# Phase 1 square scratch widened to one slot per token tile; the Wo matrix staged for the gate fold and loaded again for routing

A Trainium2 kernel in raw Bass, reviewed for correctness before it was run.

## The reference

~~~python
import numpy as np
import jax
import jax.numpy as jnp
def _softmax(x, axis=-1):
    return jax.nn.softmax(x, axis=axis)
def _gelu(x):
    return jax.nn.gelu(x, approximate=True)
def _silu(x):
    return jax.nn.silu(x)
def _sigmoid(x):
    return jax.nn.sigmoid(x)
def _layernorm(x, axis=-1, eps=1e-05):
    m = jnp.mean(x, axis=axis, keepdims=True)
    v = jnp.var(x, axis=axis, keepdims=True)
    return (x - m) / jnp.sqrt(v + eps)
def _scatter_add(tgt, idx, src, axis=0):
    return tgt.at[idx].add(src)
def _segment_sum(src, seg, n):
    return jax.ops.segment_sum(src, seg, n)
kernel_name = 'mk_prb_d1_jaxref_r4_2c641e'
def setup_inputs(seed: int=0):
    np.random.seed(seed)
    _w = jnp.asarray
    def _L0_attn_setup():
        import jax, jax.numpy as jnp
        import numpy as np
        D_MODEL = 256
        N_HEADS = 16
        D_K = D_MODEL // N_HEADS
        BASE = 10000.0
        def _rope(x):
            S = x.shape[1]
            freqs = BASE ** (-(jnp.arange(0, D_K, 2, dtype=jnp.float32) / D_MODEL))
            angles = jnp.arange(S, dtype=jnp.float32)[:, None] * freqs[None, :]
            cos = jnp.cos(angles)[None, :, None, :]
            sin = jnp.sin(angles)[None, :, None, :]
            xe, xo = (x[..., 0::2], x[..., 1::2])
            x1 = xe * cos - xo * sin
            x2 = xe * sin + xo * cos
            return jnp.stack([x1, x2], axis=-1).reshape(x.shape)
        key = jax.random.key(seed)
        ks = jax.random.split(key, 7)
        B, S = (4, 1024)
        scale = 1.0 / np.sqrt(D_MODEL)
        return {'x': jax.random.normal(ks[0], (B, S, D_MODEL), jnp.float32), 'Wq': jax.random.normal(ks[1], (D_MODEL, D_MODEL), jnp.float32) * scale, 'bq': jnp.zeros((D_MODEL,), jnp.float32), 'Wk': jax.random.normal(ks[2], (D_MODEL, D_MODEL), jnp.float32) * scale, 'bk': jnp.zeros((D_MODEL,), jnp.float32), 'Wv': jax.random.normal(ks[3], (D_MODEL, D_MODEL), jnp.float32) * scale, 'bv': jnp.zeros((D_MODEL,), jnp.float32)}
    _L0_attn_in = _L0_attn_setup()
    def _L0_ffn_setup():
        import jax, jax.numpy as jnp
        import numpy as np
        EMB = 256
        HEADS = 16
        SEQ = 512
        LATENT = 128
        N_EXP = 8
        TOP_K = 2
        EXP_DIM = 512
        BATCH = 2
        EPS = 1e-06
        def _rmsnorm(x, g):
            return x * jax.lax.rsqrt(jnp.mean(x * x, axis=-1, keepdims=True) + EPS) * g
        def _mla(h, Wq, Wdkv, Wuk, Wuv, Wo):
            B, S, D = h.shape
            hd = D // HEADS
            q = (h @ Wq).reshape(B, S, HEADS, hd)
            c = h @ Wdkv
            k = (c @ Wuk).reshape(B, S, HEADS, hd)
            v = (c @ Wuv).reshape(B, S, HEADS, hd)
            scores = jnp.einsum('bqhd,bkhd->bhqk', q, k) / jnp.sqrt(jnp.asarray(hd, h.dtype))
            causal = jnp.tril(jnp.ones((S, S), bool))
            scores = jnp.where(causal, scores, jnp.asarray(-1000000000.0, h.dtype))
            a = jax.nn.softmax(scores, axis=-1)
            out = jnp.einsum('bhqk,bkhd->bqhd', a, v).reshape(B, S, D)
            return out @ Wo
        def _moe(h, gate_w, w1, w2):
            B, S, D = h.shape
            t = h.reshape(B * S, D)
            logits = t @ gate_w
            top_v, top_i = jax.lax.top_k(logits, TOP_K)
            gates = jax.nn.softmax(top_v, axis=-1)
            T = t.shape[0]
            combine = jnp.zeros((T, N_EXP), t.dtype).at[jnp.arange(T)[:, None], top_i].add(gates)
            hid = jax.nn.silu(jnp.einsum('td,edh->teh', t, w1))
            ye = jnp.einsum('teh,ehd->ted', hid, w2)
            out = jnp.einsum('te,ted->td', combine, ye)
            return out.reshape(B, S, D)
        key = jax.random.key(seed)
        ks = jax.random.split(key, 12)
        s = 0.02
        return {'x': jax.random.normal(ks[0], (BATCH, SEQ, EMB), jnp.float32), 'g1': jnp.ones((EMB,), jnp.float32), 'Wq': jax.random.normal(ks[1], (EMB, EMB), jnp.float32) * s, 'Wdkv': jax.random.normal(ks[2], (EMB, LATENT), jnp.float32) * s, 'Wuk': jax.random.normal(ks[3], (LATENT, EMB), jnp.float32) * s, 'Wuv': jax.random.normal(ks[4], (LATENT, EMB), jnp.float32) * s, 'Wo': jax.random.normal(ks[5], (EMB, EMB), jnp.float32) * s, 'g2': jnp.ones((EMB,), jnp.float32), 'gate_w': jax.random.normal(ks[6], (EMB, N_EXP), jnp.float32) * s, 'w1': jax.random.normal(ks[7], (N_EXP, EMB, EXP_DIM), jnp.float32) * s, 'w2': jax.random.normal(ks[8], (N_EXP, EXP_DIM, EMB), jnp.float32) * s}
    _L0_ffn_in = _L0_ffn_setup()
    _d = {'L0_attn_x': _L0_attn_in['x'], 'L0_attn_Wq': _L0_attn_in['Wq'], 'L0_attn_bq': _L0_attn_in['bq'], 'L0_attn_Wk': _L0_attn_in['Wk'], 'L0_attn_bk': _L0_attn_in['bk'], 'L0_attn_Wv': _L0_attn_in['Wv'], 'L0_attn_bv': _L0_attn_in['bv'], 'L0_ffn_g1': _L0_ffn_in['g1'], 'L0_ffn_Wq': _L0_ffn_in['Wq'], 'L0_ffn_Wdkv': _L0_ffn_in['Wdkv'], 'L0_ffn_Wuk': _L0_ffn_in['Wuk'], 'L0_ffn_Wuv': _L0_ffn_in['Wuv'], 'L0_ffn_Wo': _L0_ffn_in['Wo'], 'L0_ffn_g2': _L0_ffn_in['g2'], 'L0_ffn_gate_w': _L0_ffn_in['gate_w'], 'L0_ffn_w1': _L0_ffn_in['w1'], 'L0_ffn_w2': _L0_ffn_in['w2']}
    _x0 = _d['L0_attn_x']
    _d['L0_attn_x'] = jax.random.normal(jax.random.fold_in(jax.random.key(seed), 1), (4, 2048, 256), dtype=_x0.dtype)
    del _x0
    return _d
def reference(L0_attn_x, L0_attn_Wq, L0_attn_bq, L0_attn_Wk, L0_attn_bk, L0_attn_Wv, L0_attn_bv, L0_ffn_g1, L0_ffn_Wq, L0_ffn_Wdkv, L0_ffn_Wuk, L0_ffn_Wuv, L0_ffn_Wo, L0_ffn_g2, L0_ffn_gate_w, L0_ffn_w1, L0_ffn_w2):
    def _L0_attn_ref(x, Wq, bq, Wk, bk, Wv, bv):
        import jax, jax.numpy as jnp
        import numpy as np
        D_MODEL = 256
        N_HEADS = 16
        D_K = D_MODEL // N_HEADS
        BASE = 10000.0
        def _rope(x):
            S = x.shape[1]
            freqs = BASE ** (-(jnp.arange(0, D_K, 2, dtype=jnp.float32) / D_MODEL))
            angles = jnp.arange(S, dtype=jnp.float32)[:, None] * freqs[None, :]
            cos = jnp.cos(angles)[None, :, None, :]
            sin = jnp.sin(angles)[None, :, None, :]
            xe, xo = (x[..., 0::2], x[..., 1::2])
            x1 = xe * cos - xo * sin
            x2 = xe * sin + xo * cos
            return jnp.stack([x1, x2], axis=-1).reshape(x.shape)
        B, S, D = x.shape
        Q = (x @ Wq + bq).reshape(B, S, N_HEADS, D_K)
        K = (x @ Wk + bk).reshape(B, S, N_HEADS, D_K)
        V = (x @ Wv + bv).reshape(B, S, N_HEADS, D_K)
        Q = _rope(Q)
        K = _rope(K)
        score = jnp.einsum('bsid,bsjd->bsij', Q, K) / jnp.sqrt(jnp.float32(D_K))
        attn = jax.nn.softmax(score, axis=-1)
        out = jnp.einsum('bsij,bsjd->bsid', attn, V)
        return out.reshape(B, S, D)
    def _L0_ffn_ref(x, g1, Wq, Wdkv, Wuk, Wuv, Wo, g2, gate_w, w1, w2):
        import jax, jax.numpy as jnp
        import numpy as np
        EMB = 256
        HEADS = 16
        SEQ = 512
        LATENT = 128
        N_EXP = 8
        TOP_K = 2
        EXP_DIM = 512
        BATCH = 2
        EPS = 1e-06
        def _rmsnorm(x, g):
            return x * jax.lax.rsqrt(jnp.mean(x * x, axis=-1, keepdims=True) + EPS) * g
        def _mla(h, Wq, Wdkv, Wuk, Wuv, Wo):
            B, S, D = h.shape
            hd = D // HEADS
            q = (h @ Wq).reshape(B, S, HEADS, hd)
            c = h @ Wdkv
            k = (c @ Wuk).reshape(B, S, HEADS, hd)
            v = (c @ Wuv).reshape(B, S, HEADS, hd)
            scores = jnp.einsum('bqhd,bkhd->bhqk', q, k) / jnp.sqrt(jnp.asarray(hd, h.dtype))
            causal = jnp.tril(jnp.ones((S, S), bool))
            scores = jnp.where(causal, scores, jnp.asarray(-1000000000.0, h.dtype))
            a = jax.nn.softmax(scores, axis=-1)
            out = jnp.einsum('bhqk,bkhd->bqhd', a, v).reshape(B, S, D)
            return out @ Wo
        def _moe(h, gate_w, w1, w2):
            B, S, D = h.shape
            t = h.reshape(B * S, D)
            logits = t @ gate_w
            top_v, top_i = jax.lax.top_k(logits, TOP_K)
            gates = jax.nn.softmax(top_v, axis=-1)
            T = t.shape[0]
            combine = jnp.zeros((T, N_EXP), t.dtype).at[jnp.arange(T)[:, None], top_i].add(gates)
            hid = jax.nn.silu(jnp.einsum('td,edh->teh', t, w1))
            ye = jnp.einsum('teh,ehd->ted', hid, w2)
            out = jnp.einsum('te,ted->td', combine, ye)
            return out.reshape(B, S, D)
        x = x + _mla(_rmsnorm(x, g1), Wq, Wdkv, Wuk, Wuv, Wo)
        x = x + _moe(_rmsnorm(x, g2), gate_w, w1, w2)
        return x
    x = L0_attn_x
    xn = _layernorm(x, axis=-1)
    x = x + _L0_attn_ref(xn, L0_attn_Wq, L0_attn_bq, L0_attn_Wk, L0_attn_bk, L0_attn_Wv, L0_attn_bv) + _L0_ffn_ref(xn, L0_ffn_g1, L0_ffn_Wq, L0_ffn_Wdkv, L0_ffn_Wuk, L0_ffn_Wuv, L0_ffn_Wo, L0_ffn_g2, L0_ffn_gate_w, L0_ffn_w1, L0_ffn_w2)
    return x
_drawn_inputs = setup_inputs
def setup_inputs(seed=0):
    import zlib
    import numpy as np
    out = dict(_drawn_inputs(seed))
    spreads = {'L0_attn_bq': (0.0, 2.0),
     'L0_attn_bk': (0.0, 2.0),
     'L0_attn_bv': (0.0, 2.0),
     'L0_ffn_g1': (1.0, 0.6),
     'L0_ffn_g2': (1.0, 0.6)}
    factors = {'L0_ffn_Wq': 8.0,
     'L0_ffn_Wdkv': 8.0,
     'L0_ffn_Wuk': 8.0,
     'L0_ffn_Wuv': 8.0,
     'L0_ffn_Wo': 8.0,
     'L0_attn_Wq': 2.96,
     'L0_attn_Wk': 2.903,
     'L0_ffn_gate_w': 8.0,
     'L0_ffn_w1': 8.0,
     'L0_ffn_w2': 8.0}
    for name, (base, spread) in spreads.items():
        noise = np.random.default_rng([zlib.crc32(name.encode()), seed]).standard_normal(out[name].shape)
        drawn = base * np.exp(spread * noise) if base else spread * noise
        out[name] = jnp.asarray(drawn.astype(out[name].dtype))
    for name, factor in factors.items():
        out[name] = (out[name] * factor).astype(out[name].dtype)
    return out
~~~

## The kernel before

This version failed with a data race:

~~~text
RaceCondition: Single-core race (core 0)
WRITE(p1_sq) without proper synchronization with prior op WRITE(p1_sq) which is Activation instruction #1, but this WRITE is only synchronized with Activation instructions through #0.
Prior Instruction I-2179 : ACT Activation wait:S[p1_mean_done]>=0 out=[dt.float32@p1_sq_set:[[512, 128], [1, 256]], dt.float32@p1_ss_set:[[4, 128], [1, 1]]] in=[dt.float32@p1_xn_set:[[2048, 128], [1, 256]], 0, 1, 0] func=ActivationFunctionType.Square 
Current Instruction I-2181 : ACT Activation out=[dt.float32@p1_sq_set:[[512, 128], [1, 256]], dt.float32@p1_ss_set+2:[[4, 128], [1, 1]]] in=[dt.float32@p1_xn_set+512:[[2048, 128], [1, 256]], 0, 1, 0] func=ActivationFunctionType.Square 
~~~

Parts that the change does not touch are left out, as marked.

~~~python
from contextlib import ExitStack
import concourse.bass as bass
from concourse import mybir
F32 = mybir.dt.float32
BF16 = mybir.dt.bfloat16
U32 = mybir.dt.uint32
ALU = mybir.AluOpType
ACT = mybir.ActivationFunctionType
AX_X = mybir.AxisListType.X
P = 128
B, S, D = 4, 2048, 256
T = B * S
H, DH = 16, 16
L = 128
E, F = 8, 512
KD = D // P
CT = 512
TT = CT // P
NC = S // CT
HG = 4
NG = H // HG
VW = 32
EPS_LN, EPS_RMS = 1e-5, 1e-6
KT = S // P
BIG = 1e30
Q_PART = (0, 0, 1, 1, 0, 2)
K_PART = (0, 1, 0, 1, 2, 0)
PAIR = HG // 2
HALF = 4 * DH
ROWS = P
NEG = 2 * DH
PASS_ROWS = (HALF, NEG + 2)
SUMS = DH + 1
HEAD_PIECES = [(i, pc, min(CT, (i + 1) * P - pc * CT)) for i in range(KT) for pc in range(i // TT + 1)]
def together(width):
    return PAIR if PAIR * width <= CT else 1
PAIRS = [(h, together(width), (i, pc, width)) for i, pc, width in HEAD_PIECES for h in range(0, PAIR, together(width))]
N_PAIR = len(PAIRS)
N_LOAD = 16 * (4 * len(Q_PART) + 2)
N_STORE_O = 16 * HG
SUMS_LANDED = 16 * HG
INVERTED = SUMS_LANDED + 1
INVERSE_STORED = INVERTED + 16
RAW_LANDED = 16 * 2 * HG
DIVIDED = RAW_LANDED + 1
QUOTIENT_STORED = DIVIDED + 16
SHARED = {}
HEAD_BLOCKS = 2 * B * NG
UNITS = HEAD_BLOCKS // 2
# ... lines 50 to 54 left out
N_PART = 4 * len(Q_PART) + 2
# ... lines 56 to 120 left out
def phase1_project(nc, apart, x_v, w, xn_v, qk_parts, v_dram, head_qkv, qk_heads, v_units, units):
    q6, k6, _ = units[0]
    with ExitStack() as ctx:
        sb = lambda name, shape, dt=F32: ctx.enter_context(nc.sbuf_tensor(name, shape, dt))
        sem = lambda name: ctx.enter_context(nc.semaphore(name))
        bank = lambda name: ctx.enter_context(nc.psum_tensor(name, [P, CT], F32))
        shared = SHARED["stack"] = ExitStack()
        keep = lambda name, shape, dt=F32: shared.enter_context(nc.sbuf_tensor(name, shape, dt, side="right"))
        v_rows = rows_of(v_units)
        ident = keep("ident", [P, P])
        ident_b = keep("ident_b", [P, P], BF16)
        mask_q = keep("mask_q", [P, 3, P], BF16)
        mask_k = keep("mask_k", [P, 3, P], BF16)
        ones = keep("ones", [2, CT], BF16)
        SHARED["consts"] = (ident, ident_b, mask_q, mask_k, ones)
        SHARED["chunks"] = (x_v, xn_v, w)
        wo = keep("wo", [P, KD, D + E])
        gate_x = keep("gate_x", [P, B * NC * TT, E])
        SHARED["routing"] = (wo, gate_x)
        wq = sb("p1_wq", [P, KD, D])
        wdkv = sb("p1_wdkv", [P, KD, L])
        wuk = sb("p1_wuk", [P, D])
        wuv = sb("p1_wuv", [P, D])
        g1 = sb("p1_g1", [P, KD])
        half = sb("p1_minus_half", [P, TT])
        plus_half = sb("p1_plus_half", [P, TT])
        wh = sb("p1_wh", [P, KD, 3 * D + E])
        g2 = sb("p1_g2", [P, KD])
# ... lines 149 to 151 left out
        rms = sb("p1_rms", [P, 2, TT])
        x = sb("p1_x", [P, 2, TT, D])
        xn = sb("p1_xn", [P, 2, TT, D])
        h = sb("p1_h", [P, TT, D])
        hT = sb("p1_hT", [P, 2, KD, CT])
        cT = sb("p1_cT", [P, CT])
        stats = sb("p1_stats", [P, TT, 6])
        mv = sb("p1_mv", [P, TT, 2])
        rstd = sb("p1_rstd", [P, TT])
        sq = sb("p1_sq", [P, 2, D])
        ss = sb("p1_ss", [P, TT])
        rrms = sb("p1_rrms", [P, TT])
        parts = sb("p1_parts", [P, 2, 4, 3, CT], BF16)
        rest = sb("p1_rest", [P, 4, CT])
        vx = sb("p1_vx", [P, 2, TT, H, VW])
        piece_max = sb("p1_piece_max", [P, HG, KT, NC])
        neg_max = sb("p1_neg_max", [P, P])
        neg_hi = sb("p1_neg_hi", [HG * KT, P], BF16)
        neg_lo = sb("p1_neg_lo", [HG * KT, P], BF16)
        t_ps = bank("p1_t")
        row_ps = [bank(f"p1_row{i}") for i in range(2)]
        qk_ps = [bank(f"p1_qk{j}") for j in range(2)]
        heads_ps = ctx.enter_context(nc.psum_tensor("p1_heads_ps", [P, 2 * CT], F32))
        cv_ps = bank("p1_cv")
        w_loaded = sem("p1_w_loaded")
        consts = sem("p1_consts")
        w_scaled = sem("p1_w_scaled")
        gate_steps = sem("p1_gate_steps")
        x_loaded = [sem(f"p1_x_loaded{s}") for s in range(2)]
        stats_done = sem("p1_stats_done")
        mv_done = sem("p1_mv_done")
        rstd_steps = sem("p1_rstd_steps")
        xn_done = sem("p1_xn_done")
        ss_done = sem("p1_ss_done")
        mean_done = sem("p1_mean_done")
        rrms_done = sem("p1_rrms_done")
        rms_done = sem("p1_rms_done")
        h_done = sem("p1_h_done")
# ... lines 190 to 213 left out
        QUIET = B // 2
# ... lines 215 to 221 left out
        SPOTS = 12
        WITH_PAIRS = NC * (B - QUIET) - 1
        def pairs_beside(n, spot):
            if not isinstance(n, int) or not NC * QUIET <= n < NC * QUIET + WITH_PAIRS:
                return range(0)
            j = n - NC * QUIET
            first, end = j * N_PAIR // WITH_PAIRS, (j + 1) * N_PAIR // WITH_PAIRS
            return range(first + spot * (end - first) // SPOTS, first + (spot + 1) * (end - first) // SPOTS)
        def uses(b, c):
            return (NC // 2) * b + c // 2
        @block.sync
        def _(sp):
            for c in range(2):
                sp.dma_start(x[:, c, :, :], x_v[0, c]).then_inc(x_loaded[c], 16)
            sp.dma_start(wq[:, :, :], w["ffn_Wq"].rearrange("(k p) n -> p k n", p=P)).then_inc(w_loaded, 16)
            sp.dma_start(wdkv[:, :, :], w["ffn_Wdkv"].rearrange("(k p) n -> p k n", p=P)).then_inc(w_loaded, 16)
            sp.dma_start(wuk[:, :], w["ffn_Wuk"]).then_inc(w_loaded, 16)
            sp.dma_start(wuv[:, :], w["ffn_Wuv"]).then_inc(w_loaded, 16)
            with nc.allow_non_contiguous_dma(reason="256 gains, once"):
                sp.dma_start(g1[:, :], w["ffn_g1"].rearrange("(k p) -> p k", p=P)).then_inc(w_loaded, 16)
                sp.dma_start(g2[:, :], w["ffn_g2"].rearrange("(k p) -> p k", p=P)).then_inc(w_loaded, 16)
            sp.dma_start(wh[:, :, 3 * D:], w["ffn_gate_w"].rearrange("(k p) n -> p k n", p=P)).then_inc(w_loaded, 16)
            sp.dma_start(wo[:, :, 0:D], w["ffn_Wo"].rearrange("(k p) n -> p k n", p=P)).then_inc(w_loaded, 16)
            for i, name in enumerate(("q", "k", "v")):
                sp.dma_start(wh[:, :, i * D:(i + 1) * D], w[f"attn_W{name}"].rearrange("(k p) n -> p k n", p=P)).then_inc(w_loaded, 16)
                sp.dma_start(bh[:, i, :], w[f"attn_b{name}"].partition_broadcast(P)).then_inc(w_loaded, 16)
            def store_xn(b, c, n):
                wait_apart(sp, xn_done, n + 1, apart)
                sp.dma_start(xn_v[b, c], xn[:, c % 2, :, :]).then_inc(xn_stored[c % 2], 16)
            def load_x(b, c):
                sp.dma_start(x[:, c % 2, :, :], x_v[b, c]).then_inc(x_loaded[c % 2], 16)
            def store_parts(b, c, n, j):
# ... lines 254 to 258 left out
            LOAD_SPOTS = 4
# ... lines 260 to 275 left out
            def body(b, c, n, follows):
# ... lines 277 to 283 left out
                    if c + 3 < NC:
                        load_x(b, c + 3)
                    elif b < B - 1:
                        load_x(b + 1, c + 3 - NC)
                store_parts(b, c, n, 2)
                load_beside(n, 2)
                store_parts(b, c, n, 3)
                load_beside(n, 3)
                if not follows:
                    wait_apart(sp, maxima_steps, 4, apart)
                    store_neg(sp, q6, neg_hi, neg_lo, maxima_stored)
                wait_apart(sp, heads_taken, TT * n + TT, apart)
                sp.dma_start(head_qkv[b, c], heads[:, s, :, :, :].rearrange("p t i d -> p t (i d)")).then_inc(heads_stored[s], 16)
                wait_apart(sp, vx_done, 2 * n + 2, apart)
                sp.dma_start(v_rows[b, c * CT:(c + 1) * CT, :].rearrange("(t p) x -> p t x", p=P),
                             vx[:, s, :, :, :].rearrange("p t h v -> p t (h v)")).then_inc(vx_stored[s], 16)
            for b in range(B):
                for c in range(NC):
                    if b == 0 and c == 1:
# ... lines 303 to 315 left out
        def _(pool):
            nc.gpsimd.memset(ident_b[:, :], 0.0)
            nc.gpsimd.memset(ident[:, :], 0.0).then_inc(consts, 1)
            nc.gpsimd.memset(half[:, :], -0.5)
            nc.gpsimd.memset(plus_half[:, :], 0.5).then_inc(consts, 1)
# ... lines 321 to 332 left out
            def inverse_rms(n, s):
                wait_apart(pool, ss_done, n + 1, apart)
                nc.gpsimd.tensor_scalar(meansq[:, :], ss[:, :], 1.0 / D, EPS_RMS, ALU.mult, ALU.add).then_inc(mean_done, 1)
                wait_apart(pool, mean_done, n + 1, apart)
                nc.gpsimd.tensor_tensor(rrms[:, :], meansq[:, :], half[:, :], ALU.pow).then_inc(rrms_done, 1)
# ... lines 338 to 365 left out
        def _(dve):
# ... lines 367 to 407 left out
            def split_maxima():
                dve.wait_ge(maxima_steps, 2)
                nc.vector.tensor_copy(neg_hi[:, :], t_ps[0:HG * KT, 0:P]).then_inc(maxima_steps, 1)
                dve.wait_ge(maxima_steps, 3)
                nc.vector.tensor_tensor(neg_lo[:, :], t_ps[0:HG * KT, 0:P], neg_hi[:, :], ALU.subtract).then_inc(maxima_steps, 1)
            def take_heads(n, s, u, t):
                dve.wait_ge(heads_done, TT * n + t + 1)
                if t == 0:
                    dve.wait_ge(rms_done, n + 1)
                    dve.wait_ge(heads_stored[s], 16 * u)
                nc.vector.scalar_tensor_tensor(heads[:, s, t, :, :].rearrange("p i d -> p (i d)"), heads_ps[:, 0:3 * D],
                                               rms[:, s, t:t + 1], bh[:, :, :].rearrange("p i d -> p (i d)"),
                                               ALU.mult, ALU.add)
                nc.vector.tensor_scalar(gate_x[:, bass.ds(n * TT + t, 1), :], heads_ps[:, 3 * D:3 * D + E].unsqueeze(1),
                                        rms[:, s, t:t + 1], None, ALU.mult).then_inc(heads_taken, 1)
            moments(0, 0, 0)
            normalise(0, 0, 0)
            dve.wait_ge(w_loaded, 16 * 14)
            for k in range(KD):
                last = nc.vector.tensor_scalar(wh[:, k, 3 * D:], wh[:, k, 3 * D:], g2[:, k:k + 1], None, ALU.mult)
            last.then_inc(gate_steps, 1)
            nc.vector.tensor_scalar(wh[:, :, 0:D], wh[:, :, 0:D], DH ** -0.5, None, ALU.mult)
            nc.vector.tensor_scalar(bh[:, 0, :], bh[:, 0, :], DH ** -0.5, None, ALU.mult)
            for k in range(KD):
                nc.vector.tensor_scalar(wq[:, k, :], wq[:, k, :], g1[:, k:k + 1], DH ** -0.5, ALU.mult, ALU.mult)
                last = nc.vector.tensor_scalar(wdkv[:, k, :], wdkv[:, k, :], g1[:, k:k + 1], None, ALU.mult)
            last.then_inc(w_scaled, 1)
# ... lines 435 to 465 left out
                take_heads(n, s, u, 3)
                reduce_pairs(n, 9)
                reduce_pairs(n, 10)
                reduce_pairs(n, 11)
            chunks(dve, body)
            dve.wait_ge(part2_done, 4 * B * NC)
            dve.wait_ge(gate_steps, 2)
            nc.vector.tensor_copy(rest[:, 0, :], t_ps[:, :]).then_inc(gate_steps, 1)
            dve.wait_ge(gate_steps, 4)
            nc.vector.tensor_copy(wo[:, :, D:], cv_ps[:, 0:KD * E].rearrange("p (k e) -> p k e", e=E)).then_inc(gate_steps, 1)
        @block.scalar
        def _(act):
            def squares(n, s):
                act.wait_ge(xn_done, n + 1)
                act.wait_ge(mean_done, n)
                for t in range(TT):
                    last = nc.scalar.activation(sq[:, t % 2, :], xn[:, s, t, :], ACT.Square, accum_out=ss[:, t:t + 1])
                last.then_inc(ss_done, 1)
            def part0(b, c, n, s, j):
                act.wait_ge(qk_done, 4 * n + j + 1)
                act.wait_ge(parts_stored[s], 64 * uses(b, c))
                nc.scalar.copy(parts[:, s, j, 0, :], qk_ps[j % 2][:, :]).then_inc(part0_done, 1)
            def copy_hT(n, s, k):
                act.wait_ge(t_done, KD * n + k + 1)
                nc.scalar.copy(hT[:, s, k, :], t_ps[:, :]).then_inc(hT_done, 1)
            act.wait_ge(consts, 5)
            squares(0, 0)
            for k in range(KD):
                copy_hT(0, 0, k)
            def body(b, c, n, follows):
# ... lines 496 to 501 left out
                act.wait_ge(v_done, 2 * n)
                nc.scalar.copy(cT[:, :], cv_ps[:, :]).then_inc(cT_done, 1)
                part0(b, c, n, s, 2)
                part0(b, c, n, s, 3)
                act.wait_ge(vx_stored[s], 16 * uses(b, c))
                for i in range(2):
# ... lines 508 to 511 left out
                    nc.scalar.copy(vx[:, s, 2 * i:2 * i + 2, :, 0:DH],
                                   cv_ps[:, :].rearrange("p (t h d) -> p t h d", t=2, h=H)).then_inc(vx_done, 1)
            chunks(act, body)
        @block.tensor
        def _(pe):
# ... lines 517 to 530 left out
            def turn_maxima():
                pe.wait_ge(hT_done, KD * B * NC)
                pe.wait_ge(maxima_steps, 1)
                nc.tensor.transpose(t_ps[:, 0:P], neg_max[:, :], ident[:, :]).then_inc(maxima_steps, 1)
            def values(n, i):
                pe.wait_ge(vx_done, 2 * n + i)
# ... lines 537 to 592 left out
                head_rows(n, s, 3)
                score_pairs(n, 9)
                if follows:
                    transpose_h(n + 1, 1)
                score_pairs(n, 10)
                values(n, 1)
                score_pairs(n, 11)
            chunks(pe, body)
            pe.wait_ge(maxima_steps, 4)
            for j in range(KD):
                for i in range(KD):
                    last = nc.tensor.transpose(t_ps[:, j * D + i * P:j * D + (i + 1) * P], wo[:, i, j * P:(j + 1) * P], ident[:, :])
            last.then_inc(gate_steps, 1)
            pe.wait_ge(gate_steps, 3)
            pe.wait_ge(vx_done, 2 * B * NC)
            for i in range(KD):
                for j in range(KD):
                    last = nc.tensor.matmul(cv_ps[:, i * E:(i + 1) * E], rest[:, 0, j * D + i * P:j * D + (i + 1) * P], wh[:, j, 3 * D:],
                                            start=j == 0, stop=j == KD - 1)
            last.then_inc(gate_steps, 1)
def phase2_attend(nc, apart, qk_heads, v_units, o, head_qkv, attn_rows, first_units):
    SHARED["o"] = o
    sums_of = SHARED["sums"] = nc.dram_tensor("o_with_sums", [UNITS, HG, SUMS, S], F32, kind="Internal").ap()
    inverse_of = SHARED["inverse"] = nc.dram_tensor("o_inverse_sums", [UNITS, HG, S], F32, kind="Internal").ap()
    assert UNITS == B * NG
    STEPS = [(c, kt) for c in range(NC) for kt in range(TT * (c + 1))]
    N_STEP = len(STEPS)
    LAST = [max(i for i, (c, _) in enumerate(STEPS) if c == cc) for cc in range(NC)]
    SLOTS = 3
    RING = 3
    LAG = 2
    TOTAL = N_PAIR * (UNITS - 1)
    FIRST_UNIT = """
        101 001 011 101 010 011 011 011 111 011 011 110 100 110 100 111 011 111 111 011
        011 111 011 011 110 101 011 111 011 101 111 011 111 011 001 011 011 011 011 001"""
    OTHER_UNITS = """
        100 100 010 101 011 010 011 011 011 111 011 010 011 010 010 111 011 011 011 011
        011 011 011 011 010 101 011 011 011 011 011 011 011 011 011 011 011 010 101 001"""
    SPOTS = [[[int(k) for k in step] for step in unit.split()] for unit in (FIRST_UNIT, OTHER_UNITS)]
# ... lines 632 to 634 left out
    ISSUED = [[0] * N_STEP for _ in range(UNITS)]
# ... lines 636 to 640 left out
    NEGATED_AT = [min(N_PAIR * u + 1, TOTAL) for u in range(1, UNITS)]
    TURNED_AT = [min(N_PAIR * u + 3, TOTAL) for u in range(1, UNITS)]
    def before_step(n, i):
        return ISSUED[n][i - 1] if i else ISSUED[n - 1][N_STEP - 1] if n else 0
    x_v, xn_v, w = SHARED["chunks"]
    o_v = o.rearrange("(b k g) d (c t) -> b c (g d) k t", b=B, k=KD, c=NC)
    v_rows = rows_of(v_units)
    with ExitStack() as ctx:
        sb = lambda name, shape, dt=F32: ctx.enter_context(nc.sbuf_tensor(name, shape, dt))
        sem = lambda name: ctx.enter_context(nc.semaphore(name))
        keep_sem = lambda name: SHARED["stack"].enter_context(nc.semaphore(name))
        keep = lambda name, shape: SHARED["stack"].enter_context(nc.sbuf_tensor(name, shape, F32, side="right"))
        first_x, first_xn = keep("first_x", [P, TT, D]), keep("first_xn", [P, TT, D])
        first_oT = keep("first_oT", [P, KD, CT])
        SHARED["first"] = (first_x, first_xn, first_oT)
        ident, ident_b, mask_q, mask_k, ones = SHARED["consts"]
        slots = [*first_units, (sb("p2_q6", [P, HG, S], BF16), sb("p2_k6", [P, HG, S], BF16),
                                sb("p2_vg", [P, KT, HG * VW]))]
        assert len(slots) == SLOTS
        q6, k6, vg = zip(*slots)
        probs = sb("p2_probs", [P, 2 * (LAG + 1), 2, CT])
        piece_max = sb("p2_piece_max", [P, 2, HG, KT, NC])
        neg_max = sb("p2_neg_max", [P, P])
        neg_hi = sb("p2_neg_hi", [HG * KT, P], BF16)
# ... lines 665 to 679 left out
        ring_ps = [ctx.enter_context(nc.psum_tensor(f"p2_ring{i}", [P, CT], F32)) for i in range(RING)]
        st_ps = [ctx.enter_context(nc.psum_tensor(f"p2_st{i}", [P, 2, CT], F32)) for i in range(2)]
        pv_ps = ctx.enter_context(nc.psum_tensor("p2_pv", [P, CT], F32))
# ... lines 683 to 693 left out
        inverse_steps = sem("p2_inverse_steps")
        quotient_steps = keep_sem("p2_quotient_steps")
        ones_set = sem("p2_ones_set")
        head_loaded = [sem(f"p2_head_loaded{s}") for s in range(2)]
        head_steps = sem("p2_head_steps")
        head_scored = sem("p2_head_scored")
        head_max_done = sem("p2_head_max_done")
        head_shifted = sem("p2_head_shifted")
        head_probs_done = sem("p2_head_probs_done")
        head_done = sem("p2_head_done")
        head_stored = [keep_sem(f"p2_head_stored{s}") for s in range(2)]
        o_stored = [keep_sem(f"p2_o_stored{s}") for s in range(2)]
        first_loaded = keep_sem("first_loaded")
        SHARED["attended"] = (quotient_steps, head_stored, o_stored, first_loaded)
        block = ctx.enter_context(nc.Block())
        HEADS_AT = (12, 14)
        INVERSE_AT = 10
        HEADS_STORED_AT = (7, 14)
        def turn_of(s, i):
            return (N_STEP * s + i) % (LAG + 1)
        assert SLOTS * N_STEP % (LAG + 1) == 0
        def pair_item(p):
            return 2 * p + sum(at <= p for at in TURNED_AT)
# ... lines 717 to 722 left out
        def _(sp):
# ... lines 724 to 726 left out
            def store_o(n, c):
                wait_apart(sp, pv_copied, NC * n + c + 1, apart)
                for hh in range(HG):
                    sp.dma_start(sums_of[n, hh, :, c * CT:(c + 1) * CT],
                                 pv_sb[hh * VW:hh * VW + SUMS, c % 2, :]).then_inc(o_stored[c % 2], 16)
            def load_sums(n):
                for slot in range(2):
                    wait_apart(sp, o_stored[slot], N_STORE_O * (1 + NC // 2 * (n + 1)), apart)
                if n:
                    wait_apart(sp, inverse_steps, INVERSE_STORED * n, apart)
# ... lines 737 to 740 left out
            def load_values(n):
                wait_apart(sp, inverse_steps, INVERSE_STORED * (n + 1), apart)
                if n:
                    wait_apart(sp, quotient_steps, QUOTIENT_STORED * n, apart)
                load_raw(sp, raw, spread, sums_of, inverse_of, n, quotient_steps)
            def store_values(n):
                wait_apart(sp, quotient_steps, QUOTIENT_STORED * n + DIVIDED, apart)
                store_quotient(sp, o, raw, n, quotient_steps)
            def load_heads(m, u):
                wait_apart(sp, head_done, m + 1, apart)
                sp.dma_start(head_in[:, u, :, :, :].rearrange("p i h d -> p (i h d)"), head_qkv[m]).then_inc(head_loaded[u], 16)
            def store_heads(m, u):
                wait_apart(sp, head_done, 2 + m + 1, apart)
                sp.dma_start(attn_rows[m], head_o[:, u, :, :].rearrange("p h d -> p (h d)")).then_inc(head_stored[u], 16)
            sp.sem_inc(loaded[0], N_LOAD)
            sp.sem_inc(loaded[1], N_LOAD)
# ... lines 757 to 778 left out
                            store_o(n, c)
                    if n and i == 6:
                        store_inverse(n - 1)
                    if n > 1 and i == 14:
                        store_values(n - 2)
                    if n and i == 15:
                        load_values(n - 1)
                if n + 1 < UNITS:
                    store_neg_rows(n + 1, (s + 1) % SLOTS)
            sp.dma_start(first_oT[:, :, :], o_v[0, 0]).then_inc(first_loaded, 16)
            sp.dma_start(first_xn[:, :, :], xn_v[0, 0]).then_inc(first_loaded, 16)
            sp.dma_start(first_x[:, :, :], x_v[0, 0]).then_inc(first_loaded, 16)
            store_o(UNITS - 1, NC - 1)
            store_values(UNITS - 2)
        @block.gpsimd
        def _(pool):
            nc.gpsimd.memset(piece_max[:, :, :, :, :], -3e38)
            nc.gpsimd.memset(neg_max[:, :], 0.0)
            nc.gpsimd.memset(minus_one[:, :], -1.0).then_inc(consts, 1)
            wait_apart(pool, consts, 1, apart)
            pool.sem_inc(head_steps, 1)
            STEPS_A, STEPS_B = 4, 10
# ... lines 801 to 823 left out
            def weigh_heads(m, u, stores, before):
# ... lines 825 to 839 left out
                step(nc.gpsimd.tensor_tensor(head_inv[:, :], head_sum[:, :, 0], minus_one[:, :], ALU.pow), before + 9)
                wait_apart(pool, head_stored[u], 16 * stores, apart)
                step(nc.gpsimd.tensor_tensor(head_o[:, u, :, :], terms[:, :, :, 0], terms[:, :, :, 1], ALU.add), before + 10)
                nc.gpsimd.tensor_tensor(head_o[:, u, :, :], head_o[:, u, :, :],
# ... lines 844 to 847 left out
            def divide(n):
                wait_apart(pool, quotient_steps, QUOTIENT_STORED * n + RAW_LANDED, apart)
                nc.gpsimd.tensor_tensor(raw[:, :], raw[:, :], spread[:, :], ALU.mult).then_inc(quotient_steps, 1)
            def body(n):
                for u in range(2):
# ... lines 853 to 915 left out
        def _(act):
# ... lines 917 to 931 left out
            def copy_pv(n, c):
                act.wait_ge(pv_done, LAG + 1 + N_STEP * n + LAST[c] + 1)
                act.wait_ge(o_stored[c % 2], N_STORE_O * (1 + NC // 2 * n + c // 2))
                nc.scalar.copy(pv_sb[:, c % 2, :], pv_ps[:, :]).then_inc(pv_copied, 1)
            def body(n, s):
# ... lines 937 to 948 left out
        def _(pe):
# ... lines 950 to 959 left out
            def transpose_max(n):
                g = turn_item(n)
                pe.wait_ge(neg_max_done, n + 1)
                pe.wait_ge(ring_free, g + 1)
                nc.tensor.transpose(ring_ps[g % RING][:, 0:P], neg_max[:, :], ident[:, :]).then_inc(ring_filled, 1)
            def scores(n, s, i, u):
                c, kt = STEPS[i]
# ... lines 967 to 985 left out
            def values(n, s, i):
# ... lines 987 to 995 left out
                last.then_inc(pv_done, 1)
            def maxima(first, end):
                for p in range(first, end):
                    score_pair(p)
# ... lines 1000 to 1012 left out
                for i in range(N_STEP - LAG, N_STEP):
                    values(n, s, i)
            units(body)
ROW_TILE = 256
CAP = T + ROW_TILE
N_TILE = T * 2 // ROW_TILE + E
SORTED = E * CAP + E * ROW_TILE
def phase3_route(nc, apart, x_v, xn_v, o_v, w, sorted_rows, res_v, pos_v, gates_v, table):
    sums_of, inverse_of, o = SHARED["sums"], SHARED["inverse"], SHARED["o"]
    quotients_before, head_stored, o_stored, first_loaded = SHARED["attended"]
    first_x, first_xn, first_oT = SHARED["first"]
    wo, gate_x = SHARED["routing"]
    with ExitStack() as ctx:
        sb = lambda name, shape, dt=F32: ctx.enter_context(nc.sbuf_tensor(name, shape, dt))
        sem = lambda name: ctx.enter_context(nc.semaphore(name))
        bank = lambda name: ctx.enter_context(nc.psum_tensor(name, [P, CT], F32))
        before = sb("p3_before", [P, P], BF16)
        ones = sb("p3_ones", [P, P], BF16)
        iota_e = sb("p3_iota_e", [P, E])
        iota_tile = sb("p3_iota_tile", [P, N_TILE])
        half = sb("p3_minus_half", [P, TT])
        zeros = sb("p3_zeros", [P, D])
        g2 = sb("p3_g2", [P, D])
        x = [first_x, *(sb(f"p3_x_in{c}", [P, TT, D]) for c in range(1, NC))]
        xn = [first_xn, *(sb(f"p3_xn_in{c}", [P, TT, D]) for c in range(1, NC))]
        oT = [first_oT, *(sb(f"p3_oT_in{c}", [P, KD, CT]) for c in range(1, NC))]
        sums = sb("p3_sums", [P, HG * S // P])
        inverse = sb("p3_inverse", [P, HG * S // P])
        raw = sb("p3_raw", [P, S // 2])
        spread = sb("p3_spread", [P, S // 2])
        x2 = sb("p3_x2", [P, TT, D])
        sq = sb("p3_sq", [P, TT, D])
        ss = sb("p3_ss", [P, TT])
        rrms = sb("p3_rrms", [P, NC, TT])
        res = sb("p3_res", [P, 2, TT, D])
# ... lines 1048 to 1080 left out
        mla_ps = [ctx.enter_context(nc.psum_tensor(f"p3_mla{i}_ps", [P, 2, CT], F32)) for i in range(2)]
        small_ps = bank("p3_small_ps")
        rank_ps = small_ps[:, 0:TT * E].rearrange("p (t e) -> p t e", e=E)
        total_ps = small_ps[:, TT * E:TT * E + E]
        small_loaded = sem("p3_small_loaded")
        consts = sem("p3_consts")
        loaded = [first_loaded, *(sem(f"p3_loaded{c}") for c in range(1, NC))]
        last_inverse = sem("p3_last_inverse")
        last_quotient = sem("p3_last_quotient")
        mla_done = sem("p3_mla_done")
        x2_done = sem("p3_x2_done")
        ss_done = sem("p3_ss_done")
        rms_steps = sem("p3_rms_steps")
        res_done = sem("p3_res_done")
        th_done = sem("p3_th_done")
        chain = sem("p3_chain")
        diff_done = sem("p3_diff_done")
        ediff_done = sem("p3_ediff_done")
        either_done = sem("p3_either_done")
# ... lines 1100 to 1111 left out
        ALL = B * NC
        N_LOADED = 16 * 3
# ... lines 1114 to 1124 left out
        def _(sp):
            def load(b, c):
                sp.dma_start(oT[c][:, :, :], o_v[b, c]).then_inc(loaded[c], 16)
                sp.dma_start(xn[c][:, :, :], xn_v[b, c]).then_inc(loaded[c], 16)
                sp.dma_start(x[c][:, :, :], x_v[b, c]).then_inc(loaded[c], 16)
            load(0, 1)
            sp.dma_start(g2[:, :], w["ffn_g2"].partition_broadcast(P)).then_inc(small_loaded, 16)
            load(0, 2)
            for slot in range(2):
                wait_apart(sp, o_stored[slot], N_STORE_O * (1 + NC // 2 * UNITS), apart)
            gather_sums(sp, sums, sums_of, UNITS - 1, last_inverse)
            load(0, 3)
# ... lines 1137 to 1142 left out
            wait_apart(sp, last_quotient, QUOTIENT_STORED, apart)
            wait_apart(sp, quotients_before, QUOTIENT_STORED * (UNITS - 1), apart)
            for u in range(2):
                wait_apart(sp, head_stored[u], 16 * UNITS, apart)
            def store_res(b, c):
                sp.dma_start(res_v[b, c], res[:, c % 2, :, :]).then_inc(res_stored[c % 2], 16)
# ... lines 1149 to 1177 left out
        def _(pool):
# ... lines 1179 to 1189 left out
            def inverse_rms(c, n):
                wait_apart(pool, ss_done, n + 1, apart)
                nc.gpsimd.tensor_scalar(rrms[:, c, :], ss[:, :], 1.0 / D, EPS_RMS, ALU.mult, ALU.add).then_inc(rms_steps, 1)
                wait_apart(pool, rms_steps, 2 * n + 1, apart)
                nc.gpsimd.tensor_tensor(rrms[:, c, :], rrms[:, c, :], half[:, :], ALU.pow).then_inc(rms_steps, 1)
# ... lines 1195 to 1204 left out
                        nc.gpsimd.indirect_dma_start(
                            sorted_rows, bass.IndirectOffsetOnAxis(pos[:, c, t, k:k + 1], 0), th[:, c, t, :], None
                        ).then_inc(scattered[c], 16)
            chunks(pool, body)
            for c in range(NC):
                wait_apart(pool, scattered[c], 16 * 2 * TT * B, apart)
        @block.vector
        def _(dve):
            dve.wait_ge(consts, 3)
            nc.vector.tensor_copy(base[:, :], region[:, :]).then_inc(chain, 1)
            dve.wait_ge(chain, 1)
            dve.wait_ge(small_loaded, 16)
            LINKS = 10
            def add_attention(b, c, n):
                dve.wait_ge(loaded[c], N_LOADED * (b + 1))
                dve.wait_ge(res_done, n)
                dve.wait_ge(th_done, n)
                for i in range(2):
                    dve.wait_ge(mla_done, 2 * n + i + 1)
                    nc.vector.tensor_tensor(logits[:, c, 2 * i:2 * i + 2, :], mla_ps[i][:, :, D:D + E],
                                            gate_x[:, bass.ds(n * TT + 2 * i, 2), :], ALU.add)
                    nc.vector.tensor_tensor(x2[:, 2 * i:2 * i + 2, :], mla_ps[i][:, :, 0:D], xn[c][:, 2 * i:2 * i + 2, :], ALU.add).then_inc(x2_done, 1)
            def scale_rms(b, c, n):
                dve.wait_ge(rms_steps, 2 * n + 2)
# ... lines 1229 to 1338 left out
        def _(pe):
            def project(b, c, n):
                pe.wait_ge(loaded[c], N_LOADED * (b + 1))
                pe.wait_ge(x2_done, 2 * n)
                for i in range(2):
                    for t in range(2):
                        tok = (2 * i + t) * P
                        for k in range(KD):
                            last = nc.tensor.matmul(mla_ps[i][:, t, 0:D + E], oT[c][:, k, tok:tok + P], wo[:, k, :],
                                                    start=k == 0, stop=k == KD - 1)
                    last.then_inc(mla_done, 1)
            def ranks(n):
                pe.wait_ge(either_done, n + 1)
                pe.wait_ge(place_done, n)
                for t in range(TT):
                    nc.tensor.matmul(rank_ps[:, t, :], before[:, :], either[:, t, :], start=True, stop=t == 0)
                    for t0 in range(t):
                        nc.tensor.matmul(rank_ps[:, t, :], ones[:, :], either[:, t0, :], start=False, stop=t0 == t - 1)
                for t in range(TT):
                    last = nc.tensor.matmul(total_ps, ones[:, :], either[:, t, :], start=t == 0, stop=t == TT - 1)
                last.then_inc(rank_done, 1)
            for n in range(2):
                project(0, n, n)
            pe.wait_ge(consts, 3)
            def body(b, c, n, ahead):
                if ahead >= 2:
                    project(*after(b, c + 2), n + 2)
                ranks(n)
            chunks(pe, body)
def phase4_experts(nc, apart, head_qkv, w, sorted_rows, expert_rows, attn_rows, table):
    NB = T // P - HEAD_BLOCKS
    ident = SHARED["consts"][0]
    QUADS, ALL_QUADS = NB // 2, N_TILE // 4
    RT = ROW_TILE // P
    FB = F // P
    HH = H * H
    with ExitStack() as ctx:
        sb = lambda name, shape, dt=F32: ctx.enter_context(nc.sbuf_tensor(name, shape, dt))
        sem = lambda name: ctx.enter_context(nc.semaphore(name))
        bank = lambda name: ctx.enter_context(nc.psum_tensor(name, [P, CT], F32))
# ... lines 1379 to 1430 left out
        def _(sp):
            sp.dma_start(table_sb[:, :, :], table.unsqueeze(0)).then_inc(w_loaded, 16)
            def load_block(m, u):
                wait_apart(sp, prod_done, m + 1, apart)
# ... lines 1435 to 1438 left out
            load_block(1, 1)
            wait_apart(sp, w_loaded, 16, apart)
            def body(g, has_blocks, first, last):
                for i in range(4):
                    n, u = 4 * g + i, i % 2
# ... lines 1444 to 1527 left out
        def _(act):
# ... lines 1529 to 1544 left out
            copy_rows(0)
            def body(g, has_blocks, first, last):
                for i in range(4):
                    n, u = 4 * g + i, i % 2
# ... lines 1549 to 1574 left out
        def _(pe):
# ... lines 1576 to 1603 left out
            transpose_rows(0, 0, 0)
            def body(g, has_blocks, first, last):
                for i in range(4):
                    n, u = 4 * g + i, i % 2
# ... lines 1608 to 1612 left out
def phase5_combine(nc, apart, res_v, attn_v, pos_v, gates_v, expert_rows, out_v):
    with SHARED["stack"], ExitStack() as ctx:
        sb = lambda name, shape, dt=F32: ctx.enter_context(nc.sbuf_tensor(name, shape, dt))
        sem = lambda name: ctx.enter_context(nc.semaphore(name))
# ... lines 1617 to 1680 left out
INPUTS = ["attn_x", "attn_Wq", "attn_bq", "attn_Wk", "attn_bk", "attn_Wv", "attn_bv", "ffn_g1", "ffn_Wq", "ffn_Wdkv",
          "ffn_Wuk", "ffn_Wuv", "ffn_Wo", "ffn_g2", "ffn_gate_w", "ffn_w1", "ffn_w2"]
def build(nc, w, out):
    dram = lambda name, shape, dt=F32: nc.dram_tensor(name, shape, dt, kind="Internal").ap()
# ... lines 1685 to 1702 left out
    with ExitStack() as all_phases:
        apart = all_phases.enter_context(nc.semaphore("apart"))
        with ExitStack() as ctx:
            units = [tuple(ctx.enter_context(nc.sbuf_tensor(f"unit{u}_{name}", shape, dt)) for name, shape, dt in
# ... lines 1707 to 1717 left out
def kernel(**inputs):
# ... lines 1719 to 1723 left out
    for name in INPUTS:
        a = np.ascontiguousarray(inputs[f"L0_{name}"])
        arrays[name] = a
        w[name] = nc.dram_tensor(name, list(a.shape), mybir.dt.from_np(a.dtype), kind="ExternalInput").ap()
    out = nc.dram_tensor("out", [T, D], F32, kind="ExternalOutput").ap()
# ... lines 1729 to 1732 left out
~~~

## The change

The four Square activations of a chunk should each write their own scratch slot, so no two activations of one trip touch the same bytes. To pay for the extra 2 KiB per partition, phase 1 no longer keeps `wo` resident. It loads `ffn_Wo` late into a retired slot of `x`, folds it with the gate weights, and keeps only the small product `gate_o`. Phase 2 allocates `wo` beside the other tensors prefetched for routing and loads it near its end. Phase 3 copies `gate_o` into the last columns of `wo` before the projection starts.

~~~diff
--- before.py
+++ after.py
@@ -133,11 +133,11 @@
         mask_k = keep("mask_k", [P, 3, P], BF16)
         ones = keep("ones", [2, CT], BF16)
         SHARED["consts"] = (ident, ident_b, mask_q, mask_k, ones)
         SHARED["chunks"] = (x_v, xn_v, w)
-        wo = keep("wo", [P, KD, D + E])
+        gate_o = keep("gate_o", [P, KD, E])
         gate_x = keep("gate_x", [P, B * NC * TT, E])
-        SHARED["routing"] = (wo, gate_x)
+        SHARED["routing"] = (gate_o, gate_x)
         wq = sb("p1_wq", [P, KD, D])
         wdkv = sb("p1_wdkv", [P, KD, L])
         wuk = sb("p1_wuk", [P, D])
         wuv = sb("p1_wuv", [P, D])
@@ -157,9 +157,9 @@
         cT = sb("p1_cT", [P, CT])
         stats = sb("p1_stats", [P, TT, 6])
         mv = sb("p1_mv", [P, TT, 2])
         rstd = sb("p1_rstd", [P, TT])
-        sq = sb("p1_sq", [P, 2, D])
+        sq = sb("p1_sq", [P, TT, D])
         ss = sb("p1_ss", [P, TT])
         rrms = sb("p1_rrms", [P, TT])
         parts = sb("p1_parts", [P, 2, 4, 3, CT], BF16)
         rest = sb("p1_rest", [P, 4, CT])
@@ -176,8 +176,9 @@
         w_loaded = sem("p1_w_loaded")
         consts = sem("p1_consts")
         w_scaled = sem("p1_w_scaled")
         gate_steps = sem("p1_gate_steps")
+        wo_loaded = sem("p1_wo_loaded")
         x_loaded = [sem(f"p1_x_loaded{s}") for s in range(2)]
         stats_done = sem("p1_stats_done")
         mv_done = sem("p1_mv_done")
         rstd_steps = sem("p1_rstd_steps")
@@ -240,9 +241,8 @@
             with nc.allow_non_contiguous_dma(reason="256 gains, once"):
                 sp.dma_start(g1[:, :], w["ffn_g1"].rearrange("(k p) -> p k", p=P)).then_inc(w_loaded, 16)
                 sp.dma_start(g2[:, :], w["ffn_g2"].rearrange("(k p) -> p k", p=P)).then_inc(w_loaded, 16)
             sp.dma_start(wh[:, :, 3 * D:], w["ffn_gate_w"].rearrange("(k p) n -> p k n", p=P)).then_inc(w_loaded, 16)
-            sp.dma_start(wo[:, :, 0:D], w["ffn_Wo"].rearrange("(k p) n -> p k n", p=P)).then_inc(w_loaded, 16)
             for i, name in enumerate(("q", "k", "v")):
                 sp.dma_start(wh[:, :, i * D:(i + 1) * D], w[f"attn_W{name}"].rearrange("(k p) n -> p k n", p=P)).then_inc(w_loaded, 16)
                 sp.dma_start(bh[:, i, :], w[f"attn_b{name}"].partition_broadcast(P)).then_inc(w_loaded, 16)
             def store_xn(b, c, n):
@@ -289,8 +289,9 @@
                 load_beside(n, 2)
                 store_parts(b, c, n, 3)
                 load_beside(n, 3)
                 if not follows:
+                    sp.dma_start(x[:, (NC - 1) % 2, 0:KD, :], w["ffn_Wo"].rearrange("(k p) n -> p k n", p=P)).then_inc(wo_loaded, 16)
                     wait_apart(sp, maxima_steps, 4, apart)
                     store_neg(sp, q6, neg_hi, neg_lo, maxima_stored)
                 wait_apart(sp, heads_taken, TT * n + TT, apart)
                 sp.dma_start(head_qkv[b, c], heads[:, s, :, :, :].rearrange("p t i d -> p t (i d)")).then_inc(heads_stored[s], 16)
@@ -421,9 +422,9 @@
                 nc.vector.tensor_scalar(gate_x[:, bass.ds(n * TT + t, 1), :], heads_ps[:, 3 * D:3 * D + E].unsqueeze(1),
                                         rms[:, s, t:t + 1], None, ALU.mult).then_inc(heads_taken, 1)
             moments(0, 0, 0)
             normalise(0, 0, 0)
-            dve.wait_ge(w_loaded, 16 * 14)
+            dve.wait_ge(w_loaded, 16 * 13)
             for k in range(KD):
                 last = nc.vector.tensor_scalar(wh[:, k, 3 * D:], wh[:, k, 3 * D:], g2[:, k:k + 1], None, ALU.mult)
             last.then_inc(gate_steps, 1)
             nc.vector.tensor_scalar(wh[:, :, 0:D], wh[:, :, 0:D], DH ** -0.5, None, ALU.mult)
@@ -471,16 +472,16 @@
             dve.wait_ge(part2_done, 4 * B * NC)
             dve.wait_ge(gate_steps, 2)
             nc.vector.tensor_copy(rest[:, 0, :], t_ps[:, :]).then_inc(gate_steps, 1)
             dve.wait_ge(gate_steps, 4)
-            nc.vector.tensor_copy(wo[:, :, D:], cv_ps[:, 0:KD * E].rearrange("p (k e) -> p k e", e=E)).then_inc(gate_steps, 1)
+            nc.vector.tensor_copy(gate_o[:, :, :], cv_ps[:, 0:KD * E].rearrange("p (k e) -> p k e", e=E)).then_inc(gate_steps, 1)
         @block.scalar
         def _(act):
             def squares(n, s):
                 act.wait_ge(xn_done, n + 1)
                 act.wait_ge(mean_done, n)
                 for t in range(TT):
-                    last = nc.scalar.activation(sq[:, t % 2, :], xn[:, s, t, :], ACT.Square, accum_out=ss[:, t:t + 1])
+                    last = nc.scalar.activation(sq[:, t, :], xn[:, s, t, :], ACT.Square, accum_out=ss[:, t:t + 1])
                 last.then_inc(ss_done, 1)
             def part0(b, c, n, s, j):
                 act.wait_ge(qk_done, 4 * n + j + 1)
                 act.wait_ge(parts_stored[s], 64 * uses(b, c))
@@ -598,11 +599,13 @@
                 values(n, 1)
                 score_pairs(n, 11)
             chunks(pe, body)
             pe.wait_ge(maxima_steps, 4)
+            pe.wait_ge(wo_loaded, 16)
             for j in range(KD):
                 for i in range(KD):
-                    last = nc.tensor.transpose(t_ps[:, j * D + i * P:j * D + (i + 1) * P], wo[:, i, j * P:(j + 1) * P], ident[:, :])
+                    last = nc.tensor.transpose(t_ps[:, j * D + i * P:j * D + (i + 1) * P], x[:, (NC - 1) % 2, i, j * P:(j + 1) * P],
+                                               ident[:, :])
             last.then_inc(gate_steps, 1)
             pe.wait_ge(gate_steps, 3)
             pe.wait_ge(vx_done, 2 * B * NC)
             for i in range(KD):
@@ -650,10 +653,10 @@
         sem = lambda name: ctx.enter_context(nc.semaphore(name))
         keep_sem = lambda name: SHARED["stack"].enter_context(nc.semaphore(name))
         keep = lambda name, shape: SHARED["stack"].enter_context(nc.sbuf_tensor(name, shape, F32, side="right"))
         first_x, first_xn = keep("first_x", [P, TT, D]), keep("first_xn", [P, TT, D])
-        first_oT = keep("first_oT", [P, KD, CT])
-        SHARED["first"] = (first_x, first_xn, first_oT)
+        first_oT, wo = keep("first_oT", [P, KD, CT]), keep("wo", [P, KD, D + E])
+        SHARED["first"] = (first_x, first_xn, first_oT, wo)
         ident, ident_b, mask_q, mask_k, ones = SHARED["consts"]
         slots = [*first_units, (sb("p2_q6", [P, HG, S], BF16), sb("p2_k6", [P, HG, S], BF16),
                                 sb("p2_vg", [P, KT, HG * VW]))]
         assert len(slots) == SLOTS
@@ -703,9 +706,10 @@
         head_done = sem("p2_head_done")
         head_stored = [keep_sem(f"p2_head_stored{s}") for s in range(2)]
         o_stored = [keep_sem(f"p2_o_stored{s}") for s in range(2)]
         first_loaded = keep_sem("first_loaded")
-        SHARED["attended"] = (quotient_steps, head_stored, o_stored, first_loaded)
+        wo_loaded = keep_sem("wo_loaded")
+        SHARED["attended"] = (quotient_steps, head_stored, o_stored, first_loaded, wo_loaded)
         block = ctx.enter_context(nc.Block())
         HEADS_AT = (12, 14)
         INVERSE_AT = 10
         HEADS_STORED_AT = (7, 14)
@@ -784,8 +788,9 @@
                     if n and i == 15:
                         load_values(n - 1)
                 if n + 1 < UNITS:
                     store_neg_rows(n + 1, (s + 1) % SLOTS)
+            sp.dma_start(wo[:, :, 0:D], w["ffn_Wo"].rearrange("(k p) n -> p k n", p=P)).then_inc(wo_loaded, 16)
             sp.dma_start(first_oT[:, :, :], o_v[0, 0]).then_inc(first_loaded, 16)
             sp.dma_start(first_xn[:, :, :], xn_v[0, 0]).then_inc(first_loaded, 16)
             sp.dma_start(first_x[:, :, :], x_v[0, 0]).then_inc(first_loaded, 16)
             store_o(UNITS - 1, NC - 1)
@@ -1018,11 +1023,11 @@
 N_TILE = T * 2 // ROW_TILE + E
 SORTED = E * CAP + E * ROW_TILE
 def phase3_route(nc, apart, x_v, xn_v, o_v, w, sorted_rows, res_v, pos_v, gates_v, table):
     sums_of, inverse_of, o = SHARED["sums"], SHARED["inverse"], SHARED["o"]
-    quotients_before, head_stored, o_stored, first_loaded = SHARED["attended"]
-    first_x, first_xn, first_oT = SHARED["first"]
-    wo, gate_x = SHARED["routing"]
+    quotients_before, head_stored, o_stored, first_loaded, wo_loaded = SHARED["attended"]
+    first_x, first_xn, first_oT, wo = SHARED["first"]
+    gate_o, gate_x = SHARED["routing"]
     with ExitStack() as ctx:
         sb = lambda name, shape, dt=F32: ctx.enter_context(nc.sbuf_tensor(name, shape, dt))
         sem = lambda name: ctx.enter_context(nc.semaphore(name))
         bank = lambda name: ctx.enter_context(nc.psum_tensor(name, [P, CT], F32))
@@ -1086,8 +1091,9 @@
         consts = sem("p3_consts")
         loaded = [first_loaded, *(sem(f"p3_loaded{c}") for c in range(1, NC))]
         last_inverse = sem("p3_last_inverse")
         last_quotient = sem("p3_last_quotient")
+        gate_copied = sem("p3_gate_copied")
         mla_done = sem("p3_mla_done")
         x2_done = sem("p3_x2_done")
         ss_done = sem("p3_ss_done")
         rms_steps = sem("p3_rms_steps")
@@ -1210,8 +1216,9 @@
                 wait_apart(pool, scattered[c], 16 * 2 * TT * B, apart)
         @block.vector
         def _(dve):
             dve.wait_ge(consts, 3)
+            nc.vector.tensor_copy(wo[:, :, D:], gate_o[:, :, :]).then_inc(gate_copied, 1)
             nc.vector.tensor_copy(base[:, :], region[:, :]).then_inc(chain, 1)
             dve.wait_ge(chain, 1)
             dve.wait_ge(small_loaded, 16)
             LINKS = 10
@@ -1356,8 +1363,10 @@
                         nc.tensor.matmul(rank_ps[:, t, :], ones[:, :], either[:, t0, :], start=False, stop=t0 == t - 1)
                 for t in range(TT):
                     last = nc.tensor.matmul(total_ps, ones[:, :], either[:, t, :], start=t == 0, stop=t == TT - 1)
                 last.then_inc(rank_done, 1)
+            pe.wait_ge(wo_loaded, 16)
+            pe.wait_ge(gate_copied, 1)
             for n in range(2):
                 project(0, n, n)
             pe.wait_ge(consts, 3)
             def body(b, c, n, ahead):
~~~

## The check

The check is the build for the chip, then a run in the instruction-level simulator with its race detector on. The run must end, and the outputs must be finite and agree with the reference within bounds. The ways it can end:

A. it passes
B. a data race: two accesses to the same memory (SBUF, PSUM or DRAM) that nothing orders, a PSUM bank conflict among them
C. a semaphore race: a wait that different increments can meet, or an increment or clear that is not ordered with a wait and can change what the wait sees
D. deadlock or hang: instructions wait on each other for ever, whether the build finds the cycle, the simulator stops, or the run times out
E. NaN or inf turns up in an output or on the way
F. wrong values: finite, but they differ from the reference by more than the check allows
G. a read of memory that was never written or still holds another tile's data, or an access out of bounds
H. the build refuses the kernel: no space, an operand or instruction that the hardware rules do not allow, or a check of the builder such as low-precision accumulation
I. the chip stops the program with an error

## The review, before the run

**`sq`.** The reported pair was t=0 and t=2 of one chunk. With `sq[:, t, :]` and `[P, TT, D]`, the four writes of a trip are disjoint. Across trips, `act.wait_ge(mean_done, n)` follows Pool's `wait_apart(pool, ss_done, n + 1, apart)` of the previous chunk. `ss_done` comes from that chunk's last activation, so both `sq` and `ss` are ordered.

**Wo in `x[:, 1]`.** This slot last held chunk 15 (b=3, c=3), read by DVE in `moments` and `normalise`.
- The SP DMA has no wait of its own, so it relies on earlier SP waits.
- `load_x` refills chunk n+3 into the slot of chunk n+1. That is sound if the hidden lines just above store xn of chunk n+1, waiting for `xn_done` n+2.
- On that reading, SP waited for `xn_done` ≥ 16 in body 14, before the Wo load in body 15.
- The last ordinary `x` load is issued in body 12, so nothing refills the slot afterwards.
- PE reads it after `pe.wait_ge(wo_loaded, 16)`. Nothing SP waits for before the load depends on PE's tail, so there is no cycle.

**Counts.** `w_loaded` now has wq, wdkv, wuk, wuv, g1, g2, gate and 3×2 attention loads, which is 13. DVE waits for `16 * 13`. A hidden wait for 14 would hang, but PE needs only `w_scaled`, which follows DVE's wait. `gate_steps` still runs 1 to 5, alternating DVE and PE. Both `wo_loaded` semaphores receive exactly 16, and `gate_copied` receives 1.

**The fold.** The transposes place Wo[iP+r, jP+p] at `rest[p, 0, j*D+i*P+r]`. The matmul contracts p and accumulates over j against g2-scaled gate rows, giving (Wo·G)[iP+r, e].
- The two groups in `cv_ps` run one after the other on disjoint columns, so the second `start` clears only bits that no open group needs.
- `t_ps` is free after `maxima_steps` 4, `cv_ps` after `vx_done` 32, and `rest` after `part2_done` 64.
- `gate_x` carries the rms factor, so phase 3's sum is x2·G before rrms.

**`wo` in phases 2 and 3.** SP's DMA writes columns 0:256 of each k row, and DVE writes 256:264 without waiting for that DMA. The bytes are disjoint but interleaved in a partition, so a detector that used bounding ranges would object. The existing `wh` loads interleave in the same way with no wait between them, and the earlier run reported a later activation instead. PE waits for both `wo_loaded` and `gate_copied` before the first `project`.

The phase 2 allocation reuses phase 1 bytes, as `first_x` and `first_oT` already do, and is written only at the end of phase 2. `gate_o` is written by DVE in phase 1 and read in phase 3, with phase boundaries between.

**Space.** Phase 1 changes by −2112 + 64 + 2048 = 0 bytes per partition. That matters, because my sum of phase 1 is about 212.6 of 213.0 thousand usable bytes; the Trainium skill's SBUF page puts the usable part near 208 KiB. Phases 2 to 5 grow by 64 bytes. Phase 2 is also full, but the parts that can be inferred leave more than that.

**Shapes and reads.** `x[:, 1, 0:KD, :]` and the rearranged Wo are both [128, 2, 256]. `gate_o` and `wo[:, :, D:]` are both [128, 2, 8]. Every column PE reads is written. `x2` reaches `scale_rms` through `x2_done`, `ss_done` and `rms_steps`.

**Least trusted place.** The unguarded Wo load into `x[:, 1]` deserves the least trust, since its ordering rests on a store in the previous body. Next is the rest of the fold, which the earlier run stopped too soon to exercise.

A 0.73, B 0.10, C 0.02, D 0.03, E 0.01, F 0.04, G 0.02, H 0.04, I 0.01

Forecast: A

## The result

The version passed the check. It also gave the right result on a Trainium2 chip.

## Why

**The scratch.** The earlier report names its two writes by operand. The current one reads `p1_xn_set+512` and accumulates into `p1_ss_set+2`, so it is t=2, and the prior one is t=0. Both wrote `sq[:, t % 2, :]` at slot 0, and nothing made the later wait for the earlier. The new `sq[:, t, :]` in `[P, TT, D]` gives the four activations four separate KiB per partition.

Across chunks, `act.wait_ge(mean_done, n)` orders the reuse. Pool raises `mean_done` only after `wait_apart(pool, ss_done, n + 1, apart)`, and `ss_done` comes from the last activation of the chunk. With three slots, t=3 would again have met t=0 with no wait between them.

**Space.** `wo` took 2·264·4 = 2112 bytes per partition in phase 1 and `gate_o` takes 64. `sq` grows by 2048, so the sum is unchanged. The build accepted it. Whether a wider `sq` with `wo` kept resident would have fitted was not run.

**Wo in the retired slot.** `x[:, (NC - 1) % 2, 0:KD, :]` is slot 1, last filled for chunk 15. The last ordinary refill is in body 12, through `if c + 3 < NC:`. After that, b = 3 fails `elif b < B - 1:`. The Wo load sits under `if not follows:` and has no wait of its own, so DVE's last reads of chunk 15 must be covered by waits SP has already passed.

The passing run, with the race detector on, shows that they are covered. It does not show by which line, because the start of the body and `store_parts` are not printed. Issued before DVE had finished with chunk 15, the same load would have overwritten live input.

**Counts.** `w_loaded` receives seven loads and then 3·2, which is 13, and DVE waits for `16 * 13`. Had 14 stayed, DVE would have waited for 224 with at most 208 ever arriving. Wo has its own semaphore, and PE reads the slot only after `pe.wait_ge(wo_loaded, 16)`. SP issues that load before its own `wait_apart(sp, maxima_steps, 4, apart)` and needs nothing from PE's tail, so no cycle forms.

**The fold.** `gate_steps` still climbs 1 to 5, alternating DVE and PE. The four transposes fill all 512 columns of `t_ps`, so the copy into `rest` reads nothing unwritten. In `cv_ps` the loop over `i` is outermost, so each group closes before the next `start`. The Trainium skill's PSUM page says a second start in one bank and quadrant clears the bits of an open group there. With `j` outermost, the later matmul of i=0 would have overwritten its sum.

**Phase 3.** PE waits for both `wo_loaded` and `gate_copied` before the first `project`, so all 264 columns have been written. Without the second wait, the DVE copy and the first chunk's matmuls would have been unordered. The DVE write to columns 256:264 and the DMA to columns 0:256 share no byte and need no order between them. The run does not tell whether the detector compared exact bytes or whether the end of the phase had already ordered them.

The earlier report is about Square activations whose wait is for `p1_mean_done` of at least 0, which is the first chunk, n=0. It therefore says nothing about the fold or about phase 3, and only the passing run covers those.

## On a chip

A simulator run is not a chip run, so it leaves open whether the late Wo loads and the shared PSUM bank behave the same there; the Trainium skill's PSUM page says that on the chip a lost accumulation bit gives wrong numbers and no error. For this version the reported chip run gave the right result, which answers the question for that run. No chip result is shown for the version before.

## The review in hindsight

The forecast was right. Two steps decided it. The first showed that the four `sq` writes are disjoint and that reuse is ordered through `mean_done` and `ss_done`. The second counted `w_loaded` to 13 and `gate_steps` to 5. The review named the unguarded Wo load as its weakest point and said which reading it relied on; the run agrees that the load is ordered but does not show that this reading is the reason.

One argument was weaker than it sounded: "The existing `wh` loads interleave in the same way with no wait between them, and the earlier run reported a later activation instead." Those are DMA against DMA, while `wo` is DMA against a DVE copy, and no output shows that the detector had compared the `wh` loads before it stopped. That the columns are disjoint is why no order is needed; how the detector compares ranges was not shown.

## What to carry to other kernels

When a scratch tile rotates, count the writes between two waits that cover the earlier writes and give each its own slot, even on one engine such as ScalarE: the detector here rejected two writes from the same engine's stream. When a load moves to a later place or a borrowed buffer, recount every wait on its old semaphore, find the last reader of the borrowed bytes and the wait that holds the load until that reader is done, and give the new load its own semaphore. When one tensor is filled by two engines and nothing orders the one after the other, make the reader wait for both.
